# A change to a kernel

A Trainium2 kernel in Tile for eight cores. Each change is traced through the code before it is run; then its result is given, and at the end why.

## The inputs

From the reference program:

~~~python
kernel_name = 'mk_perceiver_d1_seqx_r4_82156e'
~~~

The reference program's inputs, by name, type and shape, before any split over the cores:

~~~text
x: bfloat16 [64, 32, 256]
ctx_1024: bfloat16 [64, 257, 256]
L0_xattn_Wk: bfloat16 [256, 256]
L0_xattn_Wv: bfloat16 [256, 256]
L0_xattn_bv: bfloat16 [256]
L0_xattn_Wq: bfloat16 [256, 256]
L0_xattn_bq: bfloat16 [256]
L0_xattn_Wo: bfloat16 [256, 256]
L0_xattn_bo: bfloat16 [256]
L0_attn_w_qkv: bfloat16 [256, 3072]
L0_attn_w_gate: bfloat16 [256, 1024]
L0_attn_w_out: bfloat16 [1024, 256]
L0_ffn_gate_w: bfloat16 [8, 256]
L0_ffn_w1: bfloat16 [8, 1024, 256]
L0_ffn_w2: bfloat16 [8, 256, 1024]
L0_ffn_w3: bfloat16 [8, 1024, 256]
~~~

## The kernel

This version passes the check below.

~~~python
import numpy as np
import ml_dtypes
from concourse import bass, mybir
from concourse.libnrt import PhysicalAddress
from concourse.replica_groups import get_dma_mask_from_physical, logical_to_physical_core_id
BF = mybir.dt.bfloat16
F32 = mybir.dt.float32
U32 = mybir.dt.uint32
I32 = mybir.dt.int32
ACT = mybir.ActivationFunctionType
OP = mybir.AluOpType
AX = mybir.AxisListType
GROUPS = [list(range(8))]
ALL = ("core_a", "core_b", "hbm")
EPS = 1e-5
CAP = 128
def input_shard_spec():
    return {
        "x": (ALL, None, None),
        "ctx_1024": (ALL, None, None),
    }
def _constants():
    p = np.arange(128)
    eye = (p[:, None] == p[None, :])
    batch_of = (p[:, None] // 32 == np.arange(4)[None, :])
    causal = (p[:, None] % 32) <= np.arange(32)[None, :]
    before = p[:, None] < p[None, :]
    slots = np.broadcast_to(np.arange(1, 2 * CAP + 1)[None, :], (128, 2 * CAP))
    experts = np.broadcast_to(np.arange(8)[None, :], (128, 8))
    early = np.concatenate([eye, batch_of], axis=1)
    late = np.concatenate([causal, before, np.ones((128, 128)), slots, experts], axis=1)
    return early.astype(ml_dtypes.bfloat16), late.astype(ml_dtypes.bfloat16)
def kernel(tc, ins, outs):
    nc = tc.nc
    pe, dve, act, pool = nc.tensor, nc.vector, nc.scalar, nc.gpsimd
    out = outs[0]
    early_np, late_np = _constants()
    early_d = nc.inline_tensor(early_np, name="early_consts")
    late_d = nc.inline_tensor(late_np, name="late_consts")
    with tc.sbuf_pool(name="sb", bufs=1) as sb, \
            tc.sbuf_pool(name="wk", bufs=2) as wk, \
            tc.psum_pool(name="ps", bufs=7) as ps, \
            tc.psum_pool(name="pf", bufs=1) as pf, \
            tc.manual_schedule(engines={mybir.EngineType.PE, mybir.EngineType.Activation, mybir.EngineType.DVE}):
        def bank(name):
            return ps.tile([128, 512], F32, name=name, tag="mm")
        def tbank(name):
            return bank(name)[:].bitcast(BF)
        early = sb.tile([128, 132], BF, name="early")
        late = sb.tile([128, 32 + 2 * 128 + 2 * CAP + 8], BF, name="late")
        xin = sb.tile([128, 2, 256], BF, name="xin")
        wq = sb.tile([128, 2, 256], BF, name="wq")
        wk_ = sb.tile([128, 2, 256], BF, name="wkx")
        wv = sb.tile([128, 2, 256], BF, name="wv")
        wo = sb.tile([128, 2, 256], BF, name="wo")
        rows = sb.tile([1, 3, 256], BF, name="rows")
        ctx = [sb.tile([128, 4, 2, 256], BF, name=f"ctx{t}") for t in range(2)]
        cl = [sb.tile([4, 256], BF, name=f"cl{t}") for t in range(2)]
        gw = sb.tile([8, 256], BF, name="gw")
        wqkv = [sb.tile([128, 2, 1024], BF, name=f"wqkv{c}") for c in range(3)]
        wgate = sb.tile([128, 2, 1024], BF, name="wgate")
        wout = sb.tile([128, 8, 256], BF, name="wout")
        w1 = sb.tile([128, 8, 256], BF, name="w1")
        w3 = sb.tile([128, 8, 256], BF, name="w3")
        w2 = sb.tile([128, 2, 1024], BF, name="w2")
        def two(ap):
            return ap.rearrange("(a p) d -> p a d", p=128)
        ld = nc.sync.dma_start
        def load_ctx(b, q):
            q(out=ctx[b // 4][:, b % 4:b % 4 + 2].rearrange("p b k d -> p b (k d)"), in_=ins["ctx_1024"][b:b + 2, 0:256, :].rearrange("b (p k) d -> p b (k d)", k=2))
        warm = sb.tile([128, 512], BF, name="warm")
        dve.memset(warm[:], 0.0)
        sc = act.dma_start
        ld(out=xin[:], in_=two(ins["x"][:].rearrange("b t d -> (b t) d")))
        sc(out=early[:], in_=early_d[:])
        ld(out=wq[:], in_=two(ins["L0_xattn_Wq"][:]))
        sc(out=wk_[:], in_=two(ins["L0_xattn_Wk"][:]))
        load_ctx(0, ld)
        load_ctx(2, sc)
        start_exp = sb.tile([128, 1], BF, name="start_exp")
        act.activation(start_exp[:], warm[:, 0:1], ACT.Exp)
        ld(out=rows[:, 0, :], in_=ins["L0_xattn_bq"][:].unsqueeze(0))
        for t in range(2):
            ld(out=cl[t][:], in_=ins["ctx_1024"][4 * t:4 * t + 4, 256, :])
        ld(out=wo[:], in_=two(ins["L0_xattn_Wo"][:]))
        ld(out=wv[:], in_=two(ins["L0_xattn_Wv"][:]))
        for j, nm in ((1, "bv"), (2, "bo")):
            ld(out=rows[:, j, :], in_=ins["L0_xattn_" + nm][:].unsqueeze(0))
        ld(out=gw[:], in_=ins["L0_ffn_gate_w"][:])
        for b in (4, 6):
            load_ctx(b, ld)
        ld(out=wout[:], in_=two(ins["L0_attn_w_out"][:]))
        for c in range(3):
            ld(out=wqkv[c][:], in_=two(ins["L0_attn_w_qkv"][:, 1024 * c:1024 * c + 1024]))
        ld(out=wgate[:], in_=two(ins["L0_attn_w_gate"][:]))
        ld(out=late[:], in_=late_d[:])
        def load_expert(e, dsts):
            for dst, nm in zip(dsts, ("L0_ffn_w1", "L0_ffn_w3", "L0_ffn_w2")):
                ld(out=dst, in_=ins[nm][bass.ds(e, 1)].rearrange("o (a p) d -> p (o a) d", p=128))
        load_expert(nc.sync.partition_id(), (w1[:], w3[:], w2[:]))
        ident = early[:, 0:128]
        batch_of = early[:, 128:132]
        causal4 = late[:, 0:32].unsqueeze(1).to_broadcast([128, 4, 32])
        before = late[:, 32:160]
        ones = late[:, 160:288]
        slots = late[:, 288:288 + 2 * CAP]
        experts = late[:, 288 + 2 * CAP:]
        one_row = sb.tile([1, 128], BF, name="one_row")
        dve.memset(one_row[:], 1.0)
        neg_half = sb.tile([128, 1], F32, name="neg_half")
        dve.memset(neg_half[:], -0.5)
        vv = sb.tile([128, 2, 16, 65], BF, name="vv")
        dve.memset(vv[:, :, :, 64:65], 1.0)
        everys = [sb.tile([128, 8, 256], BF, name=f"every{t}") for t in range(2)]
        identf = sb.tile([128, 128], F32, name="identf")
        filler = pf.tile([128, 512], F32, name="filler")
        def keep_warm(n):
            for i in range(n):
                pe.matmul(filler[:, 0:256], warm[:, 0:128], warm[:, 0:256], start=True, stop=True)
        bks = {}
        steps = {}
        def cpy(e):
            return act.copy if e == "A" else dve.tensor_copy
        def normalize(dst, src, mv, rs):
            dve.tensor_scalar(dst, src, mv[:, 0:1], rs[:], op0=OP.subtract, op1=OP.mult)
        def flip_tok(src, tb):
            for h in range(2):
                pe.transpose(tb[:, h * 128:h * 128 + 128], src[:, h * 128:h * 128 + 128], ident)
        def tok_view(tb):
            return tb[:, 0:256].rearrange("p (h t) -> p h t", h=2)
        def flip_up(src, tb, dh):
            for ht in range(8):
                pe.transpose(tb[:, ht * 128:ht * 128 + 128], src[:, ht, dh * 128:dh * 128 + 128], ident)
        def up_view(tb):
            return tb.rearrange("p (a b) -> p a b", a=8)
        def flip_down(src, tb, dh):
            for ht in range(8):
                pe.transpose(tb[:, ht * 128:ht * 128 + 128], src[:, dh, ht * 128:ht * 128 + 128], ident)
        mvs, rss, sts = {}, {}, {}
        def norm_steps(tag, t, src):
            k = f"{tag}{t}"
            n = 2 if k == "c1" else 1
            w = 256 // n
            sts[k] = sb.tile([128, n, 6], F32, name=f"st_{k}")
            mvs[k] = sb.tile([128, 2], F32, name=f"mv_{k}")
            rss[k] = sb.tile([128, 1], F32, name=f"rs_{k}")
            def moments(e):
                dve.bn_aggr(mvs[k][:], sts[k][:])
                dve.tensor_scalar(rss[k][:], mvs[k][:, 1:2], EPS, None, op0=OP.add)
            steps[f"st_{k}"] = lambda e: dve.bn_stats(sts[k][:, 0], src[:, 0:w])
            if n == 2:
                steps[f"stb{t}"] = lambda e: dve.bn_stats(sts[k][:, 1], src[:, w:256])
            steps[f"mv_{k}"] = moments
            steps[f"rs_{k}"] = lambda e: pool.tensor_tensor(rss[k][:], rss[k][:], neg_half[:], op=OP.pow)
        amat = sb.tile([128, 2, 256], BF, name="amat")
        mmat = sb.tile([128, 2, 256], BF, name="mmat")
        woT = sb.tile([128, 2, 256], BF, name="woT")
        qb = sb.tile([128, 2], F32, name="qb")
        crow = sb.tile([1, 256], BF, name="crow")
        cb = sb.tile([128, 256], BF, name="cb")
        cols = sb.tile([128, 4], BF, name="cols")
        xc = sb.tile([128, 2, 256], F32, name="xc")
        x1 = sb.tile([128, 2, 256], F32, name="x1")
        x2 = sb.tile([128, 2, 256], F32, name="x2")
        xn = [sb.tile([128, 256], BF, name=f"xn{t}") for t in range(2)]
        xb = [sb.tile([128, 256], BF, name=f"xb{t}") for t in range(2)]
        ctxT = [sb.tile([128, 2, 4, 257], BF, name=f"ctxT{t}") for t in range(2)]
        xnT = [sb.tile([128, 2, 128], BF, name=f"xnT{t}") for t in range(2)]
        xbT = [sb.tile([128, 2, 128], BF, name=f"xbT{t}") for t in range(2)]
        qT = [sb.tile([128, 2, 128], BF, name=f"qT{t}") for t in range(2)]
        pr = [sb.tile([128, 257], BF, name=f"pr{t}") for t in range(2)]
        pl = [sb.tile([128, 4], BF, name=f"pl{t}") for t in range(2)]
        sm = [sb.tile([128, 1], F32, name=f"sm{t}") for t in range(2)]
        nm = [sb.tile([128, 1], F32, name=f"nm{t}") for t in range(2)]
        rc = [sb.tile([128, 1], F32, name=f"rc{t}") for t in range(2)]
        pT = [sb.tile([128, 2, 128], BF, name=f"pT{t}") for t in range(2)]
        plT = [sb.tile([4, 128], BF, name=f"plT{t}") for t in range(2)]
        oT = [sb.tile([128, 2, 128], BF, name=f"oT{t}") for t in range(2)]
        def fold_qk(e):
            bks["am"] = bank("amat_ps")
            for dh in range(2):
                for eh in range(2):
                    pe.matmul(bks["am"][:, dh * 256:dh * 256 + 256], wq[:, eh, dh * 128:dh * 128 + 128], wk_[:, eh, :], start=(eh == 0), stop=(eh == 1))
        steps["amat"] = fold_qk
        steps["camat"] = lambda e: cpy(e)(amat[:], bks["am"][:].rearrange("p (a d) -> p a d", a=2))
        def bias_cols(j):
            def run(e):
                bks["col", j] = bank(f"col_ps{j}")
                for eh in range(2):
                    pe.matmul(bks["col", j][:, eh:eh + 1], rows[0:1, j, eh * 128:eh * 128 + 128], one_row[0:1, 0:1], start=True, stop=True)
            steps[f"col{j}"] = run
            steps[f"ccol{j}"] = lambda e: act.copy(cols[:, 2 * j:2 * j + 2], bks["col", j][:, 0:2])
        def fold_bq(e):
            bks["qb"] = bank("qb_ps")
            for dh in range(2):
                for eh in range(2):
                    pe.matmul(bks["qb"][:, dh:dh + 1], wk_[:, eh, dh * 128:dh * 128 + 128], cols[:, eh:eh + 1], start=(eh == 0), stop=(eh == 1))
        steps["qb"] = fold_bq
        steps["cqb"] = lambda e: act.copy(qb[:], bks["qb"][:, 0:2])
        def transpose_wo(e):
            tb = bks["wo"] = tbank("woT")
            for eh in range(2):
                for fh in range(2):
                    pe.transpose(tb[:, eh * 256 + fh * 128:eh * 256 + fh * 128 + 128], wo[:, fh, eh * 128:eh * 128 + 128], ident)
        steps["woT"] = transpose_wo
        steps["cwoT"] = lambda e: cpy(e)(woT[:], bks["wo"][:, 0:512].rearrange("p (a d) -> p a d", a=2))
        def fold_vo(e):
            mm = bks["mm"] = bank("mmat_ps")
            for dh in range(2):
                for eh in range(2):
                    pe.matmul(mm[:, dh * 256:dh * 256 + 256], wv[:, eh, dh * 128:dh * 128 + 128], woT[:, eh, :], start=(eh == 0), stop=(eh == 1))
        steps["mmat"] = fold_vo
        steps["cmmat"] = lambda e: cpy(e)(mmat[:], bks["mm"][:].rearrange("p (a d) -> p a d", a=2))
        def fold_bias(e):
            cr = bks["cr"] = bank("crow_ps")
            for eh in range(2):
                pe.matmul(cr[0:1, 0:256], cols[:, 2 + eh:3 + eh], woT[:, eh, :], start=(eh == 0), stop=False)
            pe.matmul(cr[0:1, 0:256], one_row[0:1, 0:1], rows[0:1, 2, :], start=False, stop=True)
        def bias_rows(e):
            bks["cb"] = bank("cb_ps")
            pe.matmul(bks["cb"][:, 0:256], one_row[0:1, :], crow[:], start=True, stop=True)
        steps["crow"] = fold_bias
        steps["ccrow"] = lambda e: act.copy(crow[:], bks["cr"][0:1, 0:256])
        steps["cb"] = bias_rows
        steps["ccb"] = lambda e: act.copy(cb[:], bks["cb"][:, 0:256])
        def last_keys(e):
            tb = bks["cl"] = tbank("clT")
            for t in range(2):
                for dh in range(2):
                    pe.transpose(tb[:, (t * 2 + dh) * 4:(t * 2 + dh) * 4 + 4], cl[t][:, dh * 128:dh * 128 + 128], ident[0:4, 0:4])
        def copy_last_keys(e):
            for t in range(2):
                act.copy(ctxT[t][:, :, :, 256], bks["cl"][:, t * 8:t * 8 + 8].rearrange("p (h b) -> p h b", h=2))
        steps["clT"] = last_keys
        steps["cclT"] = copy_last_keys
        def attend(t):
            norm_steps("a", t, xin[:, t])
            steps[f"xn{t}"] = lambda e: normalize(xn[t][:], xin[:, t], mvs[f"a{t}"], rss[f"a{t}"])
            def flip_xn(e):
                bks["xn", t] = tbank(f"tb_xn{t}")
                flip_tok(xn[t], bks["xn", t])
            steps[f"txn{t}"] = flip_xn
            steps[f"cxn{t}"] = lambda e: cpy(e)(xnT[t][:], tok_view(bks["xn", t]))
            def context(b):
                def flip(e):
                    tb = bks["ctx", t, b] = tbank(f"ctxT{t}{b}")
                    tv = tb[:, 0:512].rearrange("p (h k) -> p h k", h=2)
                    for kt in range(2):
                        for dh in range(2):
                            pe.transpose(tv[:, dh, kt * 128:kt * 128 + 128], ctx[t][:, b, kt, dh * 128:dh * 128 + 128], ident)
                steps[f"tctx{t}{b}"] = flip
                steps[f"cctx{t}{b}"] = lambda e: cpy(e)(ctxT[t][:, :, b, 0:256], bks["ctx", t, b][:, 0:512].rearrange("p (h k) -> p h k", h=2))
            for b in range(4):
                context(b)
            def queries(e):
                q_ps = bks["q", t] = bank(f"q_ps{t}")
                for oh in range(2):
                    for dh in range(2):
                        pe.matmul(q_ps[:, oh * 128:oh * 128 + 128], amat[:, dh, oh * 128:oh * 128 + 128], xnT[t][:, dh, :], start=(dh == 0), stop=(dh == 1))
            def copy_queries(e):
                for oh in range(2):
                    dve.tensor_scalar(qT[t][:, oh, :], bks["q", t][:, oh * 128:oh * 128 + 128], qb[:, oh:oh + 1], 1.0 / 16.0, op0=OP.add, op1=OP.mult)
            steps[f"q{t}"] = queries
            steps[f"cq{t}"] = copy_queries
            def scores(e):
                sp = bks["s", t] = bank(f"s_ps{t}")
                for b in range(4):
                    for dh in range(2):
                        pe.matmul(sp[32 * b:32 * b + 32, 0:257], qT[t][:, dh, 32 * b:32 * b + 32], ctxT[t][:, dh, b, :], start=(dh == 0), stop=(dh == 1), tile_position=(0, 32 * b))
            steps[f"s{t}"] = scores
            steps[f"nm{t}"] = lambda e: dve.tensor_reduce(nm[t][:], bks["s", t][:, 0:257], axis=AX.X, op=OP.max, negate=True)
            steps[f"ex{t}"] = lambda e: act.activation(pr[t][:], bks["s", t][:, 0:257], ACT.Exp, bias=nm[t][:], scale=1.0, accum_out=sm[t][:])
            def last_probs(e):
                dve.tensor_tensor(pl[t][:], batch_of, pr[t][:, 256:257].to_broadcast([128, 4]), op=OP.mult)
                dve.reciprocal(rc[t][:], sm[t][:])
            def flip_probs(e):
                tb = bks["pT", t] = tbank(f"pT{t}")
                for kt in range(2):
                    pe.transpose(tb[:, kt * 128:kt * 128 + 128], pr[t][:, kt * 128:kt * 128 + 128], ident)
            steps[f"pl{t}"] = last_probs
            steps[f"pT{t}"] = flip_probs
            steps[f"pTl{t}"] = lambda e: pe.transpose(bks["pT", t][0:4, 256:384], pl[t][:], ident)
            steps[f"cpT{t}"] = lambda e: cpy(e)(pT[t][:], tok_view(bks["pT", t]))
            steps[f"cplT{t}"] = lambda e: act.copy(plT[t][:], bks["pT", t][0:4, 256:384])
            def gather(e):
                o_ps = bks["o", t] = bank(f"o_ps{t}")
                for dh in range(2):
                    for b in range(4):
                        for kt in range(2):
                            pe.matmul(o_ps[:, dh * 128 + 32 * b:dh * 128 + 32 * b + 32], ctx[t][:, b, kt, dh * 128:dh * 128 + 128], pT[t][:, kt, 32 * b:32 * b + 32], start=(dh + b + kt == 0), stop=False, skip_group_check=True)
            def gather_last(e):
                for dh in range(2):
                    pe.matmul(bks["o", t][:, dh * 128:dh * 128 + 128], cl[t][:, dh * 128:dh * 128 + 128], plT[t][:], start=False, stop=True, skip_group_check=True)
            steps[f"ol{t}"] = gather_last
            steps[f"o{t}"] = gather
            steps[f"co{t}"] = lambda e: cpy(e)(oT[t][:], bks["o", t][:, 0:256].rearrange("p (h t) -> p h t", h=2))
            def project(e):
                bks["a", t] = bank(f"a_ps{t}")
                for dh in range(2):
                    pe.matmul(bks["a", t][:, 0:256], oT[t][:, dh, :], mmat[:, dh, :], start=(dh == 0), stop=(dh == 1))
            steps[f"a{t}"] = project
            steps[f"xc{t}"] = lambda e: pool.tensor_tensor(xc[:, t], xin[:, t], cb[:], op=OP.add)
            steps[f"x1_{t}"] = lambda e: dve.scalar_tensor_tensor(x1[:, t], bks["a", t][:, 0:256], rc[t][:], xc[:, t], op0=OP.mult, op1=OP.add)
            norm_steps("b", t, x1[:, t])
            steps[f"xb{t}"] = lambda e: normalize(xb[t][:], x1[:, t], mvs[f"b{t}"], rss[f"b{t}"])
            def flip_xb(e):
                bks["xb", t] = tbank(f"tb_xb{t}")
                flip_tok(xb[t], bks["xb", t])
            steps[f"txb{t}"] = flip_xb
            steps[f"cxb{t}"] = lambda e: cpy(e)(xbT[t][:], tok_view(bks["xb", t]))
        for t in range(2):
            bias_cols(t)
            attend(t)
        steps["identf"] = lambda e: dve.tensor_copy(identf[:], ident)
        gg = sb.tile([128, 2, 16, 64], BF, name="gg")
        qk = [sb.tile([128, 8, 2, 128], BF, name=f"qk{t}") for t in range(2)]
        og = [sb.tile([128, 16, 64], BF, name=f"og{t}") for t in range(2)]
        ogT = [sb.tile([128, 8, 128], BF, name=f"ogT{t}") for t in range(2)]
        def feature_steps(t, j2):
            k = f"{t}{j2}"
            ex = sb.tile([128, 512], BF, name=f"ex{k}")
            def project(e):
                f_ps = bks["f", k] = bank(f"f_ps{k}")
                for ji in range(2):
                    j = 2 * j2 + ji
                    for s in range(2):
                        for dh in range(2):
                            pe.matmul(f_ps[:, (2 * ji + s) * 128:(2 * ji + s) * 128 + 128], wqkv[s][:, dh, j * 128:j * 128 + 128], xbT[t][:, dh, :], start=(dh == 0), stop=(dh == 1))
            pos = sb.tile([128, 512], BF, name=f"pos{k}")
            phi = qk[t][:, 2 * j2:2 * j2 + 2].rearrange("p j s t -> p (j s t)")
            def exponent(v):
                if v in "EF":
                    act.activation(ex[:], bks["f", k][:], ACT.Relu, scale=-1.0)
                    act.activation(ex[:], ex[:], ACT.Exp, scale=-1.0)
                else:
                    act.activation(ex[:], bks["f", k][:], ACT.Exp)
            def split(v):
                if v in "DC":
                    (dve if v == "D" else pool).tensor_scalar(ex[:], ex[:], 1.0, None, op0=OP.min)
                else:
                    act.activation(pos[:], bks["f", k][:], ACT.Relu)
            def clamp(v):
                if v == "B":
                    pool.tensor_scalar(ex[:], ex[:], 1.0, None, op0=OP.min)
            def join(v):
                if v in "DC":
                    dve.scalar_tensor_tensor(phi, bks["f", k][:], 1.0, ex[:], op0=OP.add, op1=OP.max)
                elif v == "A":
                    dve.scalar_tensor_tensor(phi, ex[:], 1.0, pos[:], op0=OP.min, op1=OP.add)
                else:
                    (dve if v == "F" else pool).tensor_tensor(phi, ex[:], pos[:], op=OP.add)
            steps["f" + k] = project
            steps["e" + k] = exponent
            steps["cl" + k] = split
            steps["c2" + k] = clamp
            steps["u" + k] = join
        def head_steps(t, c):
            k = f"{t}{c}"
            ogv = og[t][:].rearrange("p (g i q) d -> p g q i d", g=2, q=2)
            ggv = gg[:, t].rearrange("p (g i q) d -> p g q i d", g=2, q=2)
            ogf = og[t][:].rearrange("p h d -> p (h d)")
            def values(e):
                bks["v", k] = bank(f"v_ps{k}")
                for dh in range(2):
                    pe.matmul(bks["v", k][:], xbT[t][:, dh, :], wqkv[2][:, dh, 512 * c:512 * c + 512], start=(dh == 0), stop=(dh == 1))
            def gates(e):
                bks["g", k] = bank(f"g_ps{k}")
                for dh in range(2):
                    pe.matmul(bks["g", k][:], xbT[t][:, dh, :], wgate[:, dh, 512 * c:512 * c + 512], start=(dh == 0), stop=(dh == 1))
            steps["v" + k] = values
            steps["cv" + k] = lambda e: act.copy(vv[:, t, 8 * c:8 * c + 8, 0:64], bks["v", k][:].rearrange("p (h d) -> p h d", h=8))
            steps["g" + k] = gates
            steps["cg" + k] = lambda e: act.activation(gg[:, t, 8 * c:8 * c + 8, :], bks["g", k][:].rearrange("p (h d) -> p h d", h=8), ACT.Tanh, scale=0.5)
            def scores(e):
                ats = bks["at", k] = [bank(f"at_ps{k}{q}") for q in range(2)]
                for i in range(4):
                    j = 4 * c + i
                    for b in range(4):
                        tok = slice(32 * b, 32 * b + 32)
                        for q in range(2):
                            pe.matmul(ats[q][tok, i * 32:i * 32 + 32], qk[t][64 * q:64 * q + 64, j, 1, tok], qk[t][64 * q:64 * q + 64, j, 0, tok], start=True, stop=True, tile_position=(64 * q, 32 * b))
            steps["at" + k] = scores
            am = [sb.tile([128, 4, 32], BF, name=f"am{k}{q}") for q in range(2)]
            def mix(e):
                nvs = bks["n", k] = []
                for q in range(2):
                    nvs.append(bank(f"n_ps{k}{q}")[:, 0:260].rearrange("p (h d) -> p h d", h=4))
                    for i in range(4):
                        for b in range(4):
                            tok = slice(32 * b, 32 * b + 32)
                            pe.matmul(nvs[q][tok, i, :], am[q][tok, i, :], vv[tok, t, 8 * c + 2 * i + q, :], start=True, stop=True, tile_position=(32 * b, 32 * b))
            steps["n" + k] = mix
            def gate_steps(q):
                z = f"{k}{q}"
                dn = sb.tile([128, 4], F32, name=f"dn{z}")
                rd = sb.tile([128, 4], F32, name=f"rd{z}")
                og1 = sb.tile([128, 4, 64], BF, name=f"og1{z}")
                def divide(e):
                    eng = pool if e == "P" else dve
                    eng.tensor_tensor(ogv[:, c, q], og1[:], rd[:].unsqueeze(2).to_broadcast([128, 4, 64]), op=OP.mult)
                steps["am" + z] = lambda e: dve.tensor_tensor(am[q][:], bks["at", k][q][:, 0:128].rearrange("p (h t) -> p h t", h=4), causal4, op=OP.mult)
                steps["dn" + z] = lambda e: dve.tensor_scalar(dn[:], bks["n", k][q][:, :, 64], 2.0, 2e-6, op0=OP.mult, op1=OP.add)
                steps["og" + z] = lambda e: dve.scalar_tensor_tensor(og1[:], ggv[:, c, q], 1.0, bks["n", k][q][:, :, 0:64], op0=OP.add, op1=OP.mult)
                steps["rd" + z] = lambda e: dve.reciprocal(rd[:], dn[:])
                steps["om" + z] = divide
            for q in range(2):
                gate_steps(q)
            def flip(e):
                tb = bks["fl", k] = tbank(f"ogT{k}")
                for kt in range(4):
                    pe.transpose(tb[:, kt * 128:kt * 128 + 128], ogf[:, (4 * c + kt) * 128:(4 * c + kt) * 128 + 128], ident)
            steps["fl" + k] = flip
            steps["cfl" + k] = lambda e: cpy(e)(ogT[t][:, 4 * c:4 * c + 4], bks["fl", k][:, 0:512].rearrange("p (k t) -> p k t", k=4))
            def output(c0, c1):
                if c == 0:
                    bks["y", t] = bank(f"y_ps{t}")
                for kt in range(4 * c, 4 * c + 4):
                    pe.matmul(bks["y", t][:, c0:c1], ogT[t][:, kt, :], wout[:, kt, c0:c1], start=(kt == 0), stop=(kt == 7), skip_group_check=True)
            def route(e):
                for kt in range(4 * c, 4 * c + 4):
                    for part in range(2):
                        pe.matmul(bks["sc", t][:, 0:8], ogT[t][:, kt, :], wog[:, part, kt, :], start=False, stop=(kt == 7 and part == 1))
            steps["y" + k] = lambda e: output(0, 128 if k == "11" else 256)
            if k == "11":
                steps["z11"] = lambda e: output(128, 256)
            steps["sc" + k] = route
        gcT = sb.tile([128, 2, 8], F32, name="gcT")
        gcen = sb.tile([8, 256], F32, name="gcen")
        gsum = sb.tile([8, 1], F32, name="gsum")
        woutT = sb.tile([128, 2, 8, 128], BF, name="woutT")
        gch = sb.tile([128, 2, 16], BF, name="gch")
        wog = sb.tile([128, 2, 8, 8], BF, name="wog")
        wogf = sb.tile([128, 8, 8], F32, name="wogf")
        x1T = [sb.tile([128, 2, 128], F32, name=f"x1T{t}") for t in range(2)]
        m8 = sb.tile([128, 2, 8], F32, name="m8")
        i8 = sb.tile([128, 2, 8], U32, name="i8")
        oh = sb.tile([128, 2, 2, 8], F32, name="oh")
        mask = sb.tile([128, 2, 8], BF, name="mask")
        posm = sb.tile([128, 2, 8], BF, name="posm")
        xh = sb.tile([128, 2, 256], BF, name="xh")
        pick = sb.tile([128, 2, 8, CAP], BF, name="pick")
        nmr = sb.tile([128, 1], F32, name="nmr")
        silu_ready = sb.tile([128, 1], F32, name="silu_ready")
        fullest = sb.tile([128, 1], F32, name="fullest")
        fullest_i = sb.tile([128, 1], I32, name="fullest_i")
        def sum_gate(e):
            dve.tensor_reduce(gsum[:], gw[:], axis=AX.X, op=OP.add)
            dve.tensor_scalar(gsum[:], gsum[:], 1.0 / 256.0, None, op0=OP.mult)
        def flip_gate(e):
            bks["gc"] = bank("gcT_ps")
            for dh in range(2):
                pe.transpose(bks["gc"][:, dh * 8:dh * 8 + 8], gcen[:, dh * 128:dh * 128 + 128], identf[0:8, 0:8])
        def split_gate(e):
            dve.tensor_copy(gch[:, :, 0:8], gcT[:])
            dve.tensor_tensor(gch[:, :, 8:16], gcT[:], gch[:, :, 0:8], op=OP.subtract)
        def fold_router(e):
            bks["wog"] = bank("wog_ps")
            rv = bks["wog"][:, 0:128].rearrange("p (k e) -> p k e", k=8)
            for kt in range(8):
                for dh in range(2):
                    pe.matmul(rv[:, kt, :], woutT[:, dh, kt, :], gch[:, dh, :], start=(dh == 0), stop=(dh == 1))
        def split_router(e):
            rv = bks["wog"][:, 0:128].rearrange("p (k e) -> p k e", k=8)
            dve.tensor_tensor(wogf[:], wogf[:], rv[:, :, 0:8], op=OP.add)
            dve.tensor_copy(wog[:, 0], wogf[:])
            dve.tensor_tensor(wog[:, 1], wogf[:], wog[:, 0], op=OP.subtract)
        steps["gs"] = sum_gate
        steps["gcen"] = lambda e: dve.tensor_scalar(gcen[:], gw[:], gsum[:], None, op0=OP.subtract)
        steps["gcT"] = flip_gate
        steps["cgcT"] = lambda e: act.copy(gcT[:], bks["gc"][:, 0:16].rearrange("p (h e) -> p h e", h=2))
        steps["gch"] = split_gate
        steps["wog"] = fold_router
        steps["cwogf"] = lambda e: act.copy(wogf[:], bks["wog"][:, 0:128].rearrange("p (k e) -> p k e", k=8)[:, :, 8:16])
        steps["cwog"] = split_router
        def wout_steps(dh):
            def flip(e):
                tb = bks["wt", dh] = tbank("woutT")
                for kt in range(8):
                    pe.transpose(tb[:, kt * 128:kt * 128 + 128], wout[:, kt, dh * 128:dh * 128 + 128], ident)
            steps[f"wt{dh}"] = flip
            steps[f"cwt{dh}"] = lambda e: act.copy(woutT[:, dh], up_view(bks["wt", dh]))
        def picks(t, h):
            dve.tensor_tensor(pick[:, t, :, 64 * h:64 * h + 64], slots[:, 64 * h:64 * h + 64].unsqueeze(1).to_broadcast([128, 8, 64]), posm[:, t].unsqueeze(2).to_broadcast([128, 8, 64]), op=OP.is_equal)
        def router_steps(t):
            def flip_x1(e):
                bks["xt", t] = bank(f"xt_ps{t}")
                for h in range(2):
                    pe.transpose(bks["xt", t][:, h * 128:h * 128 + 128], x1[:, t, h * 128:h * 128 + 128], identf[:])
            def base_scores(e):
                bks["sc", t] = bank(f"sc_ps{t}")
                for h in range(2):
                    pe.matmul(bks["sc", t][:, 0:8], x1T[t][:, h, :], gcT[:, h, :], start=(h == 0), stop=False)
            def positions(e):
                bks["pos", t] = bank(f"pos_ps{t}")
                if t == 1:
                    pe.matmul(bks["pos", t][:, 0:8], ones, mask[:, 0], start=True, stop=False)
                pe.matmul(bks["pos", t][:, 0:8], before, mask[:, t], start=(t == 0), stop=True)
            steps[f"xt{t}"] = flip_x1
            steps[f"cxt{t}"] = lambda e: cpy(e)(x1T[t][:], bks["xt", t][:, 0:256].rearrange("p (k t) -> p k t", k=2))
            steps[f"sx{t}"] = base_scores
            steps[f"m8{t}"] = lambda e: dve.max(m8[:, t], bks["sc", t][:, 0:8])
            steps[f"i8{t}"] = lambda e: dve.max_index(i8[:, t], m8[:, t], bks["sc", t][:, 0:8])
            steps[f"oh{t}"] = lambda e: dve.tensor_tensor(oh[:, t], experts.unsqueeze(1).to_broadcast([128, 2, 8]), i8[:, t, 0:2].unsqueeze(2).to_broadcast([128, 2, 8]), op=OP.is_equal)
            steps[f"mk{t}"] = lambda e: dve.tensor_tensor(mask[:, t], oh[:, t, 0], oh[:, t, 1], op=OP.add)
            steps[f"pos{t}"] = positions
            steps[f"posm{t}"] = lambda e: dve.scalar_tensor_tensor(posm[:, t], bks["pos", t][:, 0:8], 1.0, mask[:, t], op0=OP.add, op1=OP.mult)
            def residual(c0, c1):
                dve.tensor_tensor(x2[:, t, c0:c1], x1[:, t, c0:c1], bks["y", t][:, c0:c1], op=OP.add)
            steps[f"x2_{t}"] = lambda e: residual(0, 256 if t == 0 else 128)
            if t == 1:
                steps["x2b1"] = lambda e: residual(128, 256)
            norm_steps("c", t, x2[:, t])
            steps[f"pick{t}"] = lambda e: picks(t, 0)
        steps["nmr"] = lambda e: dve.tensor_scalar(nmr[:], mvs["c0"][:, 0:1], rss["c0"][:], -1.0, op0=OP.mult, op1=OP.mult)
        def rows_first(e):
            if e == "A":
                act.activation(xh[:, 0], x2[:, 0], ACT.Identity, bias=nmr[:], scale=rss["c0"][:])
            else:
                normalize(xh[:, 0], x2[:, 0], mvs["c0"], rss["c0"])
        steps["xh0"] = rows_first
        steps["xh1"] = lambda e: normalize(xh[:, 1], x2[:, 1], mvs["c1"], rss["c1"])
        def count_full(e):
            bks["full"] = bank("full_ps")
            for t in range(2):
                pe.matmul(bks["full"][:, 0:8], ones, mask[:, t], start=(t == 0), stop=(t == 1))
        def find_fullest(e):
            dve.tensor_reduce(fullest[:], bks["full"][:, 0:8], axis=AX.X, op=OP.max)
            dve.tensor_copy(fullest_i[:], fullest[:])
        steps["full"] = count_full
        steps["fulli"] = find_fullest
        steps["silu"] = lambda e: act.activation(silu_ready[:], warm[:, 0:1], ACT.Silu)
        w1T = sb.tile([128, 2, 8, 128], BF, name="w1T")
        w3T = sb.tile([128, 2, 8, 128], BF, name="w3T")
        w2T = sb.tile([128, 8, 256], BF, name="w2T")
        def up_steps(k, dh):
            src, dst = ((w1, w1T), (w3, w3T))[k]
            def flip(e):
                bks["up", k, dh] = tbank("wT")
                flip_up(src, bks["up", k, dh], dh)
            steps[f"up{k}{dh}"] = flip
            steps[f"cup{k}{dh}"] = lambda e: act.copy(dst[:, dh], up_view(bks["up", k, dh]))
        def down_weights(dh):
            tb = tbank("w2T")
            flip_down(w2, tb, dh)
            act.copy(w2T[:, :, dh * 128:dh * 128 + 128], up_view(tb))
        d_banks = {}
        def pack(h):
            for dh in range(2):
                d_banks[h, dh] = bank(f"d_ps{h}{dh}")
                for t in range(2):
                    pe.matmul(d_banks[h, dh][:], xh[:, t, dh * 128:dh * 128 + 128], pick[:, t, :, 64 * h:64 * h + 64], start=(t == 0), stop=(t == 1))
        def pack_first(t):
            for dh in range(2):
                if t == 0:
                    d_banks[0, dh] = bank(f"d_ps0{dh}")
                pe.matmul(d_banks[0, dh][:], xh[:, t, dh * 128:dh * 128 + 128], pick[:, t, :, 0:64], start=(t == 0), stop=(t == 1))
        steps["pack0"] = lambda e: pack_first(0)
        steps["pack"] = lambda e: pack_first(1)
        for t in range(2):
            for j in range(4):
                feature_steps(t, j)
            for c in range(2):
                head_steps(t, c)
                up_steps(t, c)
            wout_steps(t)
            router_steps(t)
        cstats = [(mvs[f"c{t}"], rss[f"c{t}"]) for t in range(2)]
        keep_warm(17)
        order = """
            st_a0 amat st_a1 tctx01 mv_a0 rs_a0 tctx00 col0 identf col1 mv_a1 xn0 camat:D cctx01:A tctx03 txn0 ccol0 ccol1 cctx00:D cctx03:A woT
            cxn0:D qb rs_a1 tctx02 cqb q0 xn1 txn1 clT cwoT:D cctx02:A crow cq0 tctx10 cxn1:D cclT s0 q1 tctx12 nm0 ccrow cctx10:D cb cq1 tctx11 ex0
            tctx13 pT0 mmat pl0 ccb cpT0:D xc0 cctx12:D cctx11:D pTl0 o0 cctx13:A cplT0 ol0 gs cmmat:A s1 gcen co0:A a0 nm1 ex1 x1_0 xc1 wt0 gcT st_b0
            pl1 mv_b0 pT1 wt1 rs_b0 pTl1 cgcT xb0 cpT1:A cplT1 o1 cwt0 ol1 txb0 xt0 co1:D a1 cxb0:D f01 f00 cwt1 cxt0:A e01:D gch x1_1 f02 e00:D st_b1
            v01 mv_b1 cl01:D e02:A g00 u01:D rs_b1 cv01 f03 cl02:A e03:D v00 cl00:D xb1 u00:D cg00 u02:A txb1 cl03:D g01 cv00 cxb1:D cg01 u03:D at00
            am000 f13 at01 am001 am011 e13:D am010 n00 cl13:D f12 e12:F wog dn000 u13:D dn001 og000 n01 og001 f11 dn010 f10 cwogf cl12:F dn011 cwog
            e11:D g10 u12:F rd000 og010 cl11:D og011 v11 u11:D e10:F at11 cl10:F rd001 u10:F g11 am111 rd011 cg10 cv11 om000:P v10 om001:P at10 am110
            rd010 om010:D cg11 am101 n11 dn110 dn111 am100 cv10 xt1 fl00 og110 om011:P rd110 fl01 om110:P rd111 n10 cfl00:A og111 dn100 sx0 sc00 dn101
            cfl01:A sc01 rd100 og100 om111:P om100:P og101 rd101 y00 m80 cxt1:A y01 i80 om101:D oh0 mk0 fl10 x2_0 fl11 cfl10:D silu cfl11:A st_c0 pos0
            sx1 posm0 sc10 sc11 mv_c0 y10 y11 rs_c0 pick0 m81 i81 nmr z11 oh1 x2_1 xh0:A x2b1 st_c1 up11 stb1 up10 mk1 mv_c1 pos1 posm1 rs_c1 up00
            cup11 cup10 pick1 xh1 cup00 full pack0 fulli fill:1 pack up01
        """
        def follow(items):
            for item in items.split():
                name, _, eng = item.partition(":")
                if name == "fill":
                    keep_warm(int(eng))
                else:
                    steps[name](eng)
        follow(order)
        recvs = []
        wt = sb.tile([128, 2, 4], F32, name="wt")
        ohw = sb.tile([128, 2, 2, 8], F32, name="ohw")
        comb = sb.tile([128, 2, 8], F32, name="comb")
        def dispatch(h):
            send = sb.tile([128, 8, 2, 64], BF, name=f"send{h}")
            recv = sb.tile([128, 8, 2, 64], BF, name=f"recv{h}")
            for dh in range(2):
                eng = act.copy if dh == 0 else dve.tensor_copy
                eng(send[:, :, dh, :], d_banks[h, dh][:].rearrange("p (e c) -> p e c", e=8))
            sendf = send[:].rearrange("p e h c -> p e (h c)")
            recvf = recv[:].rearrange("p e h c -> p e (h c)")
            with tc.collective(replica_groups=GROUPS, shared_outs=[recvf], sems=1, stream=f"disp{h}") as cc:
                inc = cc.remote_dma_broadcast_einops(recvf, sendf, remote_sem=cc.sems[0], rearrange="R p S f -> S p R f")
                cc.wait_inc(cc.sems[0], inc, acquire=[recvf])
            recvs.append(recv)
        def gate_weights():
            dve.tensor_tensor(wt[:, :, 0], m8[:, :, 1], m8[:, :, 0], op=OP.subtract)
            for t in range(2):
                dve.tensor_tensor(wt[:, t, 0:1], wt[:, t, 0:1], cstats[t][1][:], op=OP.mult)
            act.activation(wt[:, :, 1], wt[:, :, 0], ACT.Tanh, scale=0.5)
        def combine_weights():
            dve.tensor_scalar(wt[:, :, 2], wt[:, :, 1], -0.5, 0.5, op0=OP.mult, op1=OP.add)
            dve.tensor_scalar(wt[:, :, 3], wt[:, :, 1], 0.5, 0.5, op0=OP.mult, op1=OP.add)
            dve.tensor_tensor(ohw[:], oh[:], wt[:, :, 2:4].unsqueeze(3).to_broadcast([128, 2, 2, 8]), op=OP.mult)
            dve.tensor_tensor(comb[:], ohw[:, :, 0], ohw[:, :, 1], op=OP.add)
        picks(0, 1)
        used = nc.values_load(fullest_i[0:1, 0:1], engines=mybir.ALL_ENGINES, min_val=0, max_val=256)
        late_comb = sb.tile([128, 2, 8], F32, name="late_comb")
        xhT = sb.tile([128, 2, 2, 128], BF, name="xhT")
        late_sl = sb.tile([128, 256], BF, name="late_sl")
        raw1, raw3 = [w[:].rearrange("p a (b d) -> p (a b) d", b=4) for w in wqkv[0:2]]
        raw2 = wqkv[2][:]
        flat1 = wgate[:].rearrange("p a (b d) -> p a b d", b=8)
        flat3, flat2 = [c[:].rearrange("p b k d -> p (b k d)") for c in ctx]
        flat3 = flat3.rearrange("p (a b d) -> p a b d", a=2, b=8)
        flat2 = flat2.rearrange("p (a d) -> p a d", a=8)
        lateT = qk[0][:].rearrange("p j s t -> p j (s t)")
        late_tb = filler[:].bitcast(BF)
        with tc.If(used > CAP):
            gate_weights()
            combine_weights()
            dve.scalar_tensor_tensor(late_comb[:], posm[:], float(CAP) + 0.5, comb[:], op0=OP.is_gt, op1=OP.mult)
            for t in range(2):
                flip_tok(xh[:, t], late_tb)
                dve.tensor_copy(xhT[:, :, t, :], tok_view(late_tb))
            with tc.For_i(0, 8) as e:
                load_expert(e, (raw1, raw3, raw2))
                for dh in range(2):
                    for raw, flat in ((raw1, flat1), (raw3, flat3)):
                        flip_up(raw, late_tb, dh)
                        act.copy(flat[:, dh], up_view(late_tb))
                    flip_down(raw2, late_tb, dh)
                    act.copy(flat2[:, :, dh * 128:dh * 128 + 128], up_view(late_tb))
                for ht in range(8):
                    h1 = filler[:, 0:256]
                    h3 = filler[:, 256:512]
                    for wT, hp in ((flat1, h1), (flat3, h3)):
                        for dh in range(2):
                            pe.matmul(hp, wT[:, dh, ht, :], xhT[:, dh].rearrange("p t c -> p (t c)"), start=(dh == 0), stop=(dh == 1))
                    act.activation(late_sl[:], h1, ACT.Silu)
                    dve.tensor_tensor(lateT[:, ht], late_sl[:], h3, op=OP.mult)
                for t in range(2):
                    yp = filler
                    for ht in range(8):
                        pe.matmul(yp[:, 0:256], lateT[:, ht, t * 128:t * 128 + 128], flat2[:, ht, :], start=(ht == 0), stop=(ht == 7))
                    dve.scalar_tensor_tensor(x2[:, t], yp[:, 0:256], late_comb[:, t, bass.ds(e, 1)], x2[:, t], op0=OP.mult, op1=OP.add)
        picks(1, 1)
        dispatch(0)
        follow("cup01")
        down_weights(0)
        pack(1)
        dispatch(1)
        down_weights(1)
        gate_weights()
        combine_weights()
        pwT = sb.tile([CAP, 8, 2, 128], BF, name="pwT")
        pw = sb.tile([128, 2, 8, CAP], BF, name="pw")
        def weigh(t, g):
            dve.tensor_tensor(pw[:, t, 4 * g:4 * g + 4], pick[:, t, 4 * g:4 * g + 4], comb[:, t, 4 * g:4 * g + 4].unsqueeze(2).to_broadcast([128, 4, CAP]), op=OP.mult)
        def scatter_weights(t):
            tb = tbank(f"pwT{t}")
            for e in range(8):
                pe.transpose(tb[:, e * 128:e * 128 + 128], pw[:, t, e], ident)
            tv = tb.rearrange("p (e t) -> p e t", e=8)
            act.copy(pwT[:, 0:4, t, :], tv[:, 0:4])
            dve.tensor_copy(pwT[:, 4:8, t, :], tv[:, 4:8])
        hT = sb.tile([128, 8, 8, CAP], BF, name="hT")
        for half in range(2):
            for ht in range(8):
                h1 = bank(f"h1{half}{ht}")
                h3 = bank(f"h3{half}{ht}")
                for wT, hp in ((w1T, h1), (w3T, h3)):
                    for dh in range(2):
                        pe.matmul(hp[:], wT[:, dh, ht, :], recvs[half][:, :, dh, :], start=(dh == 0), stop=(dh == 1))
                sl = wk.tile([128, 512], BF, name=f"sl{half}{ht}", tag="sl", bufs=3)
                act.activation(sl[:], h1[:], ACT.Silu)
                dve.tensor_tensor(hT[:, ht, :, 64 * half:64 * half + 64], sl[:].rearrange("p (r c) -> p r c", r=8), h3[:].rearrange("p (r c) -> p r c", r=8), op=OP.mult)
                if half == 0 and ht in (2, 3, 4, 5):
                    weigh((ht - 2) // 2, ht % 2)
        yrecvs = []
        res = sb.tile([128, 2, 256], BF, name="res")
        def return_rows(dh, groups):
            ysend = sb.tile([CAP, 8, 128], BF, name=f"ysend{dh}")
            yrecv = sb.tile([CAP, 8, 128], BF, name=f"yrecv{dh}")
            yrecvs.append(yrecv)
            for i, (r0, r1) in enumerate(groups):
                yp = bank(f"yp{dh}{r0}")
                for r in range(r0, r1):
                    for ht in range(8):
                        pe.matmul(yp[:, (r - r0) * 128:(r - r0) * 128 + 128], hT[:, ht, r, :], w2T[:, ht, dh * 128:dh * 128 + 128], start=(ht == 0), stop=(ht == 7))
                eng = dve.tensor_copy if i == len(groups) - 1 else act.copy
                eng(ysend[:, r0:r1], yp[:, 0:(r1 - r0) * 128].rearrange("p (r d) -> p r d", d=128))
            with tc.collective(replica_groups=GROUPS, shared_outs=[yrecv[:]], sems=1, stream=f"back{dh}") as cc:
                inc = cc.remote_dma_broadcast_einops(yrecv[:], ysend[:], remote_sem=cc.sems[0], rearrange="R p S f -> S p R f")
                cc.wait_inc(cc.sems[0], inc, acquire=[yrecv[:]])
        scatter_weights(0)
        return_rows(0, ((0, 4), (4, 8)))
        return_rows(1, ((0, 4), (4, 6), (6, 8)))
        def add_rows(t, dh):
            r_ps = bank(f"r_ps{t}{dh}")
            cols = slice(dh * 128, dh * 128 + 128)
            for e in range(8):
                pe.matmul(r_ps[:, 0:128], pwT[:, e, t, :], yrecvs[dh][:, e, :], start=(e == 0), stop=(e == 7))
            dve.tensor_tensor(res[:, t, cols], x2[:, t, cols], r_ps[:, 0:128], op=OP.add)
        scatter_weights(1)
        for dh in range(2):
            for t in range(2):
                add_rows(t, dh)
        ov = out[:].rearrange("b q d -> (b q) d").rearrange("(r t p) d -> p r t d", r=8, t=2)
        with tc.collective(replica_groups=GROUPS, shared_outs=[every[:] for every in everys], sems=3, stream="rows") as cc:
            for arm in tc.SwitchCoreId([mybir.EngineType.Pool, mybir.EngineType.SP], n=512):
                rank = arm.logical % 8
                root = arm.logical - rank
                arrivals = 0
                for r in range(1, 8):
                    src = logical_to_physical_core_id(root + r, arm.node_id_4)
                    dst = logical_to_physical_core_id(root, arm.node_id_4)
                    engines = get_dma_mask_from_physical(src, dst)
                    arrivals += bin(engines).count("1")
                    if r == rank:
                        pa = PhysicalAddress.from_phys(dst)
                        for dh in range(2):
                            cols = slice(dh * 128, dh * 128 + 128)
                            for t in range(2):
                                cc.remote_dma(everys[t][:, rank, cols], res[:, t, cols], remote_sem=cc.sems[dh * (t + 1)], pid=pa.pnc, routing_id=pa.rid, dma_engine_mask=engines)
                if rank == 0:
                    nc.sync.dma_start(out=ov[:, 0], in_=res[:])
                    cc.wait_entry_barrier(synchronizes=[every[:] for every in everys])
                    cc.wait_inc(cc.sems[0], 2 * arrivals, acquire=[every[:] for every in everys])
                    for t in range(2):
                        cc.wait_inc(cc.sems[1 + t], arrivals, acquire=[everys[t][:]])
                        nc.sync.dma_start(out=ov[:, 1:8, t], in_=everys[t][:, 1:8])
~~~

## The check

Each version is built for the chip and then run in the instruction-level simulator with its race detector on. The run must end, and the outputs must be finite and agree with the reference within bounds. A version can fail by a data race, a semaphore race, a deadlock, NaN or inf, wrong values, a read of memory that it has not written, or a refusal by the build. The simulator fills memory that was never written with NaN and refuses most reads of bytes that still belong to an earlier tile. Tile gives a tile its slot at its first write; tiles of one tag take their slots in the order in which the code first writes them, while other ready work may be reordered; a deadlock over slots is found when the kernel is built.

## Change 1, to the kernel above

~~~diff
--- before.py
+++ after.py
@@ -84,11 +84,11 @@
             ld(out=cl[t][:], in_=ins["ctx_1024"][4 * t:4 * t + 4, 256, :])
         ld(out=wo[:], in_=two(ins["L0_xattn_Wo"][:]))
         ld(out=wv[:], in_=two(ins["L0_xattn_Wv"][:]))
+        for b in (4, 6):
+            load_ctx(b, ld)
         for j, nm in ((1, "bv"), (2, "bo")):
             ld(out=rows[:, j, :], in_=ins["L0_xattn_" + nm][:].unsqueeze(0))
         ld(out=gw[:], in_=ins["L0_ffn_gate_w"][:])
-        for b in (4, 6):
-            load_ctx(b, ld)
         ld(out=wout[:], in_=two(ins["L0_attn_w_out"][:]))
         for c in range(3):
             ld(out=wqkv[c][:], in_=two(ins["L0_attn_w_qkv"][:, 1024 * c:1024 * c + 1024]))
@@ -567,17 +567,17 @@
         cstats = [(mvs[f"c{t}"], rss[f"c{t}"]) for t in range(2)]
         keep_warm(17)
         order = """
-            st_a0 amat st_a1 tctx01 mv_a0 rs_a0 tctx00 col0 identf col1 mv_a1 xn0 camat:D cctx01:A tctx03 txn0 ccol0 ccol1 cctx00:D cctx03:A woT
-            cxn0:D qb rs_a1 tctx02 cqb q0 xn1 txn1 clT cwoT:D cctx02:A crow cq0 tctx10 cxn1:D cclT s0 q1 tctx12 nm0 ccrow cctx10:D cb cq1 tctx11 ex0
-            tctx13 pT0 mmat pl0 ccb cpT0:D xc0 cctx12:D cctx11:D pTl0 o0 cctx13:A cplT0 ol0 gs cmmat:A s1 gcen co0:A a0 nm1 ex1 x1_0 xc1 wt0 gcT st_b0
-            pl1 mv_b0 pT1 wt1 rs_b0 pTl1 cgcT xb0 cpT1:A cplT1 o1 cwt0 ol1 txb0 xt0 co1:D a1 cxb0:D f01 f00 cwt1 cxt0:A e01:D gch x1_1 f02 e00:D st_b1
-            v01 mv_b1 cl01:D e02:A g00 u01:D rs_b1 cv01 f03 cl02:A e03:D v00 cl00:D xb1 u00:D cg00 u02:A txb1 cl03:D g01 cv00 cxb1:D cg01 u03:D at00
-            am000 f13 at01 am001 am011 e13:D am010 n00 cl13:D f12 e12:F wog dn000 u13:D dn001 og000 n01 og001 f11 dn010 f10 cwogf cl12:F dn011 cwog
-            e11:D g10 u12:F rd000 og010 cl11:D og011 v11 u11:D e10:F at11 cl10:F rd001 u10:F g11 am111 rd011 cg10 cv11 om000:P v10 om001:P at10 am110
-            rd010 om010:D cg11 am101 n11 dn110 dn111 am100 cv10 xt1 fl00 og110 om011:P rd110 fl01 om110:P rd111 n10 cfl00:A og111 dn100 sx0 sc00 dn101
-            cfl01:A sc01 rd100 og100 om111:P om100:P og101 rd101 y00 m80 cxt1:A y01 i80 om101:D oh0 mk0 fl10 x2_0 fl11 cfl10:D silu cfl11:A st_c0 pos0
-            sx1 posm0 sc10 sc11 mv_c0 y10 y11 rs_c0 pick0 m81 i81 nmr z11 oh1 x2_1 xh0:A x2b1 st_c1 up11 stb1 up10 mk1 mv_c1 pos1 posm1 rs_c1 up00
-            cup11 cup10 pick1 xh1 cup00 full pack0 fulli fill:1 pack up01
+            tctx00 amat cctx00:A st_a0 mv_a0 st_a1 rs_a0 col0 mv_a1 xn0 identf ccol0 txn0 tctx03 tctx01 cxn0:A qb rs_a1 tctx02 camat:D cctx03:A q0 xn1
+            cqb clT cctx02:A txn1 cctx01:D woT cq0 cclT tctx11 tctx10 cwoT:D s0 cxn1:A col1 tctx12 tctx13 cctx11:D q1 cctx10:A ccol1 nm0 ex0 crow pT0
+            cctx12:D gs ccrow mmat pl0 cpT0:D gcen cctx13:A cq1 cmmat:D pTl0 cplT0 cb o0 ol0 ccb xc0 s1 nm1 co0:A gcT a0 x1_0 ex1 wt1 st_b0 pT1 xc1
+            pl1 wt0 mv_b0 cgcT pTl1 cpT1:A rs_b0 gch o1 cplT1 xb0 ol1 cwt1 cwt0 xt0 cxt0:A co1:D txb0 a1 cxb0:D f00 f01 x1_1 e00:D f02 f03 e01:D st_b1
+            mv_b1 e02:D cl00:D u00:D g01 v00 cl01:D e03:F cl02:D cl03:F u01:D rs_b1 at00 u02:D v01 xb1 cv00 u03:F am001 am000 g00 txb1 cxb1:D cg01
+            at01 am010 n00 am011 cv01 cg00 dn000 dn001 f11 e11:D n01 f12 og000 wog e12:E og001 rd000 cwogf rd001 cl11:D cl12:E f10 dn011 e10:D dn010
+            u11:D og010 g10 v10 og011 f13 g11 rd010 cwog om001:P om000:P cv10 u12:E v11 e13:D cg10 om010:P rd011 cl10:D u10:D cg11 at10 cl13:D cv11
+            om011:P u13:D fl00 fl01 am100 am101 at11 cfl00:A am110 n10 sx0 cfl01:A am111 dn100 dn101 n11 og101 xt1 rd101 og100 dn110 sc00 sc01 y00
+            rd100 og110 om101:P cxt1:A rd110 y01 om100:P m80 silu dn111 i80 og111 oh0 rd111 mk0 fl10 cfl10:A om110:P x2_0 pos0 st_c0 om111:P posm0
+            mv_c0 sx1 fl11 sc10 cfl11:D y10 sc11 y11 z11 rs_c0 pick0 m81 nmr i81 x2_1 xh0:A oh1 x2b1 st_c1 up11 up01 cup11 stb1 mk1 mv_c1 pos1 posm1
+            pack0 up00 full cup01 cup00 pick1 rs_c1 xh1 fill:1 pack
         """
         def follow(items):
             for item in items.split():
@@ -656,7 +656,7 @@
                     dve.scalar_tensor_tensor(x2[:, t], yp[:, 0:256], late_comb[:, t, bass.ds(e, 1)], x2[:, t], op0=OP.mult, op1=OP.add)
         picks(1, 1)
         dispatch(0)
-        follow("cup01")
+        follow("up10 fulli cup10")
         down_weights(0)
         pack(1)
         dispatch(1)
~~~

### Trace

1. The diff, in order.
 - Loads: `load_ctx(4, ld)` and `load_ctx(6, ld)` move ahead of the `bv`, `bo` and gate loads. They touch `ctx[1]`, `rows` and `gw`.
 - `order`: the whole list is rewritten. It touches every tile of tag `mm` (7 PSUM banks), the engine suffixes, and the presence of some names.
 - `follow("cup01")` becomes `follow("up10 fulli cup10")`. It touches `w3T`, bank `("up",1,0)`, `bks["full"]`, `fullest` and `fullest_i`.

2. Load move. Could a consumer now read `ctx[1]` or `rows` too early? The destinations are distinct `sb` tiles, and every load is still traced before `follow(order)`. Tile derives the waits from the accesses, so changing the queue position changes time only. This closes.

3. Opening of the new order, counted in live `mm` banks.
 - `tctx00` 1, `amat` 2, `cctx00:A` 1, `col0` 2, `ccol0` 1.
 - `txn0 tctx03 tctx01` 4, `cxn0` 3, `qb` 4, `tctx02` 5, `camat` 4, `cctx03` 3, `q0` 4, `cqb` 3.
 - `clT` 4, `cctx02` 3, `txn1` 4, `cctx01` 3, `woT` 4, `cq0` 3, `cclT` 2.
 - `tctx11 tctx10` 4, `cwoT` 3, `s0` 4, `cxn1` 3, `col1` 4, `tctx12 tctx13` 6, `cctx11` 5, `q1` 6, and then the copies bring it down.
 - Data: `qb` reads `cols[:, 0:2]` after `ccol0`. `crow` reads `cols[:, 2:4]` after `ccol1`, and `woT` after `cwoT`. `s0` reads all four context copies and `cclT`. The peak is 6 of 7, so no slot cycle forms here.

4. Middle trip. Does `at00` or `n00` run before its operands exist?
 - `at00` needs features j = 0..3, and `u00:D` and `u01:D` both precede it. `am001 am000` and `cv00` precede `n00`. `og000` needs `gg` for c = 0, and `cg00` precedes it.
 - Banks: after `at00` the live set is f02, f03, g01, v00 and two `at`, which is 6.
 - Later, at `g11`, the live set is wog, f10, g10, v10, f13 and g11, at most 7 if f12 is still counted. The bank of f12 is last read by `cl12:E`, the ScalarE Relu, before that point, so 6 remain.
 - Every allocation finds a free slot in code order.

5. New suffix `E`. `e12:E` takes `if v in "EF"`: Relu with scale -1 and then Exp with scale -1, which gives exp(min(x,0)). `cl12:E` writes `pos` by Relu. `u12:E` reaches `(dve if v == "F" else pool).tensor_tensor(phi, ex[:], pos[:], op=OP.add)`, whose operands are all SBUF. The Trainium skill (PSUM page) bars GpSimd from PSUM, and none is touched. The value equals the other variants' formula. `om001:P` likewise uses the SBUF tiles `og1` and `rd`. Legal.

6. Tail of the order: `... up11 up01 cup11 stb1 mk1 mv_c1 pos1 posm1 pack0 up00 full cup01 cup00 pick1 rs_c1 xh1 fill:1 pack`.
 - `pack0` needs `xh0:A` and `pick0`, both earlier. `xh1` follows `rs_c1`. `pack` follows `pick1` and `xh1`.
 - Banks: up01, d00 and d01 are 3, up00 makes 4, full makes 5, and `cup01` and `cup00` leave 3: d00, d01 and full.
 - The old tail held `up10 cup10 fulli`. The new one holds none of them; all three now stand in the later `follow`.

7. `up10` and `cup10`. Is `w3T[:, 0]` written before use? The first reader is the `for half in range(2)` loop, which comes after the second `follow`. With full, up10 and the later w2T and d banks, no more than 7 are live, and `fulli` itself needs only its own bank. This closes.

8. `fulli`. Who writes `fullest_i` before its first read?
 - The writer is `dve.tensor_copy(fullest_i[:], fullest[:])` in `find_fullest`, reached only through `steps["fulli"]`. No memset of `fullest_i` is printed, and the tile is declared once in `sb`.
 - The reader is `used = nc.values_load(fullest_i[0:1, 0:1], engines=mybir.ALL_ENGINES, min_val=0, max_val=256)`.
 - Code after the change runs in this sequence: `follow(order)` without `fulli`, then the definitions, `picks(0, 1)`, `values_load`, `with tc.If(used > CAP)`, `picks(1, 1)`, `dispatch(0)`, and then `follow("up10 fulli cup10")`.
 - The write is therefore traced after the read.

9. Could the scheduler move the write ahead of the load? Dependencies are taken from the access history as instructions are traced, so a later write to the same bytes is write-after-read and must follow the load. Moreover, DVE is in `manual_schedule`, and an `If` lies between the two as a discrete unit. At the load, `fullest_i` has had no write at all, so it has no slot contents from this kernel.

10. Could the value be harmless? `min_val` and `max_val` state a range; they do not initialise bytes. The load runs unconditionally on every core, before the branch that depends on it. The read of four unwritten bytes occurs on every schedule, with no input dependence. It is met before any output is formed.

11. Weighing. The bank counts stay within 7, the engine variants are legal, and the moved loads are ordered by their accesses. The one fault is the `fullest_i` load placed ahead of its only writer. It is certain, and is expected to show as a read of memory that was never written.

Verdict before the run: it reads memory that it has not written, or goes out of bounds (chance of passing: 3 in 100).

### Result

The version read memory that it had not written, or went out of bounds.

~~~text
concourse.bass_interp.WorkerFailure: Worker process crashed during simulation: 1 (exit code 1), 2 (exit code 1), 3 (exit code 1), 4 (exit code 1), 5 (exit code 1), 6 (exit code 1), 7 (exit code 1), 8 (exit code 1)
Worker 1 raised RuntimeError: Attempt to read data for sbuf tensor fullest_i_246 (id: 111) accessed memory that's uninitialized
(The other workers' errors are in this exception's `raised`, and on stderr.)
~~~

## Trying a fix

Step 8 found it: the uninitialized sbuf tensor fullest_i_246 (id: 111), named by Worker 1, is the `fullest_i` that `values_load` reads before `fulli` writes it. Workers 1 to 8 crashed. The repair puts `fulli` between `full` and that load; `up10` and `cup10` may stay late.

~~~diff
--- before.py
+++ after.py
@@ -578,5 +578,5 @@
             rd100 og110 om101:P cxt1:A rd110 y01 om100:P m80 silu dn111 i80 og111 oh0 rd111 mk0 fl10 cfl10:A om110:P x2_0 pos0 st_c0 om111:P posm0
             mv_c0 sx1 fl11 sc10 cfl11:D y10 sc11 y11 z11 rs_c0 pick0 m81 nmr i81 x2_1 xh0:A oh1 x2b1 st_c1 up11 up01 cup11 stb1 mk1 mv_c1 pos1 posm1
-            pack0 up00 full cup01 cup00 pick1 rs_c1 xh1 fill:1 pack
+            pack0 up00 full cup01 cup00 pick1 rs_c1 xh1 fulli fill:1 pack
         """
         def follow(items):
@@ -657,5 +657,5 @@
         picks(1, 1)
         dispatch(0)
-        follow("up10 fulli cup10")
+        follow("up10 cup10")
         down_weights(0)
         pack(1)
~~~

`fulli` now follows `full` and precedes `values_load` in the code, so the load waits for a written integer. At that point only two d banks and the full bank are live, and no new bank is taken. `up10` and `cup10` still fill `w3T` before the first half. A recount of the whole order finds every step once, its producers earlier, and at most six banks live. The remaining risk is a hidden fault in the rewritten list that the crash came before. Chance of passing: 92 in 100.

The patched version passed the check.

The run confirms that the load no longer reads unwritten bytes and that the rewritten list hid no second fault the check finds; no chip ran it. It is a cure: the count is written before its reader. It gives up only the late place of `fulli`; `up10 cup10` stay late. `fulli` could also stand after `pack`, still ahead of the load. Neither hunk was run alone.

## Why change 1 failed

The rule that decides the case is that memory must be written before it is read, and it comes from the stated check. Tile takes dependencies from the accesses as they are traced, so it never pulls a later write to the same bytes ahead of a load. Before the change `fulli` stood ahead of the load in the code, in `full pack0 fulli fill:1 pack up01`, so Tile made the load wait for its write.

A chip (not run) would load whatever those bytes held. If an expert had more than `CAP` rows and the value were 128 or less, the `If` would be skipped and that expert's rows past `CAP` lost. With no overflow, `late_comb` is zero and the branch adds nothing. Harm there depends on the data and on the value left in the bytes.

The trace in hindsight. The verdict before the run was right. Steps 8 and 9 decided it, and both hold. Step 4 miscounts one side figure: "f02, f03, g01, v00 and two `at`, which is 6". `e03:F` and `cl03:F` are the last reads of f03's bank, and both stand before `at00`, so the live banks are f02, g01, v00 and two `at`, which is 5. Its conclusion about slots stands. The failing run supports step 10: the range in `min_val` and `max_val` did not make the read legal. It also shows that no slot deadlock stopped the build, and the pass of the patched version agrees with the steps that cleared the moved loads, the suffix `E` and the late `up10` and `cup10`.

To carry over. When a scheduling list is rewritten and a step moves from it to a later call, find the step's only writes and check that every reader between the old and the new place, such as a `values_load` feeding an `If`, still comes after them.
